# A change to a kernel

A Trainium2 kernel in raw Bass. Each change is traced through the code before it is run; then its result is given, and at the end why.

## The inputs

From the reference program:

~~~python
kernel_name = 'mk_xattn_ffn_d1_seqx_r4_0ca18f'
~~~

The reference program's inputs, by name, type and shape:

~~~text
x: float32 [16, 128, 1024]
ctx_4096: float32 [16, 128, 1024]
L0_xattn_Wq: float32 [512, 128]
L0_xattn_Wk: float32 [512, 128]
L0_xattn_Wv: float32 [512, 128]
L0_xattn_Wo: float32 [128, 512]
L0_xattn_bo: float32 [128]
L0_xattn_g: float32 [1, 128, 1]
L0_ffn_Wq: float32 [64, 1024]
L0_ffn_Wr: float32 [48, 64]
L0_ffn_aux_keys: float32 [256, 64]
L0_ffn_aux_values: float32 [256, 1024]
L0_ffn_Wvd: float32 [64, 1024]
L0_ffn_Wvu: float32 [1024, 64]
L0_ffn_Wu1: float32 [256, 1024]
L0_ffn_bu1: float32 [256]
L0_ffn_Wu2: float32 [1, 256]
L0_ffn_bu2: float32 [1]
L0_ffn_gate_w1: float32 []
L0_ffn_gate_bias: float32 []
L0_ffn_log_rel: float32 [256]
~~~

## The kernel

This version passes the check below. Parts that the changes do not touch are left out, as marked.

~~~python
import concourse.bass as bass
from concourse import mybir
from contextlib import ExitStack
F32 = mybir.dt.float32
F32R = mybir.dt.float32r
ALU = mybir.AluOpType
ACT = mybir.ActivationFunctionType
AX = mybir.AxisListType.X
P = 128
B = 16
C = 128
N = 1024
H, DH = 8, 64
HD = H * DH
T = HD // P
J = N // P
HALF = N // 2
PAIR = 2 * H
EARLY = 8
YB = 4
BY_VECTOR = (4, 8, 12, 13, 14, 15)
BLK = 32
QUAD = P // BLK
MOVED = 16 * QUAD * QUAD
LN_EPS = 1e-5
NORM_FLOOR = 1e-24
BOT, RDIM, NSLOT, TOPK, VB = 64, 48, 256, 8, 64
UH = N // 4
UQ = UH + BOT
FAR = 3.0e38
TAU_LOW, TAU_HIGH, EARLY_EXIT = 0.5, 2.0, 0.05
def wait(engine, sem, value):
    if value > 0:
        engine.wait_ge(sem, value)
def place(h):
    return (h % 2) * (H // 2) + h // 2
def attention_ffn_kernel(nc, x, ctx_rows, ctx_cols, WqT_raw, WkT_raw, Wv_rows, WoT_rows, bo_row, g_col, Wuq_cols,
# ... lines 38 to 40 left out
    with ctx:
        def sb(name, shape, dt=F32, scope=ctx):
            return scope.enter_context(nc.sbuf_tensor(name, shape, dt))
        def sem(name):
            return ctx.enter_context(nc.semaphore(name))
# ... lines 46 to 52 left out
        VV = sb("VV", [P, NSLOT // P, P])
        with ExitStack() as whole:
            scoreB = sb("scoreB", [P, 2 * NSLOT], scope=whole)
        score_lo = sb("score_lo", [P, 2 * NSLOT], F32R)
# ... lines 57 to 59 left out
        o_sb = sb("o_sb", [P, 2, J, C])
# ... lines 61 to 71 left out
        l2 = sb("l2", [P, J])
        rn = sb("rn", [P, J])
# ... lines 74 to 78 left out
        l2c = sb("l2c", [P, J])
# ... lines 80 to 87 left out
        kt = sb("kt", [P, T, N], scope=att)
# ... lines 89 to 91 left out
        ekT = sb("ekT", [P, T, QUAD, J * BLK], scope=att)
        ctxT = sb("ctxT", [P, 2, J, C], scope=att)
# ... lines 94 to 101 left out
        valuesT = stage2[:, 0:2 * N].rearrange("p (j s) -> p j s", j=J)
        WvdT = stage2[:, 2 * N:2 * N + HD].rearrange("p (j d) -> p j d", j=J)
        keysT = stage2[0:BOT, 2 * N + HD:2 * N + HD + NSLOT]
        WrT = stage2[0:BOT, 3 * N:3 * N + RDIM]
        Wr_in = stage2[0:RDIM, 3 * N + 64:3 * N + 64 + BOT]
        rkT = stage2[0:RDIM, 3 * N + 256:3 * N + 256 + NSLOT]
        ffn = ExitStack()
        Wuq_in = sb("Wuq_in", [P, J, UQ], scope=ffn)
        WuqT = [sb(f"WuqT{s}", [P, J, UQ], F32R, ffn) for s in ("_hi", "_lo")]
# ... lines 111 to 115 left out
        hT = [sb(f"hT{s}", [P, 2, J, C], F32R, ffn) for s in ("_hi", "_lo")]
        Wu2 = sb("Wu2", [P, UH], scope=ffn)
        units = sb("units", [P, 2, UH], scope=ffn)
        query_hi = sb("query_hi", [P, B, C], F32R, ffn)
# ... lines 120 to 134 left out
        replaced = sb("replaced", [P, NSLOT], scope=ffn)
        score_hi = sb("score_hi", [P, 2 * NSLOT], F32R, ffn)
        logits = sb("logits", [P, 2, NSLOT], scope=ffn)
        nlmax = sb("nlmax", [P, 2], scope=ffn)
        w_sb = sb("w_sb", [P, 2, NSLOT], scope=ffn)
# ... lines 140 to 142 left out
        wT = sb("wT", [P, 2, NSLOT // P, C], scope=ffn)
# ... lines 144 to 155 left out
        ob = ps("ob", [P, HALF])
# ... lines 157 to 159 left out
        def unit_psum(b):
            return gm if b < EARLY else turn[:, b % 2 * HALF:(b % 2 + 1) * HALF]
        def early_step(b, i):
            return 4 * (b - B - 1) + i
        small = [gm[:, :], ob[:, :]]
        w_psum = turn[:, 0:NSLOT]
# ... lines 166 to 168 left out
        def query_psum(b):
            return q_slot[:, b % 2 * HALF:b % 2 * HALF + P] if b >= B - 2 else small[b % 2][:, 0:P]
        def queries(b):
            if b == B:
                return range(B - 2, B)
            return range(2 * (b - EARLY - 1), 2 * (b - EARLY))
# ... lines 175 to 185 left out
        log_rel_in = sem("log_rel_in")
# ... lines 187 to 199 left out
        vv_prod = sem("vv_prod")
        vv_copied = sem("vv_copied")
        rk_prod = sem("rk_prod")
        rk_copied = sem("rk_copied")
        b1_prod = sem("b1_prod")
        score_ready = sem("score_ready")
# ... lines 206 to 214 left out
        ctx_hi_done = sem("ctx_hi_done")
        ctx_lo_done = sem("ctx_lo_done")
        k_prod = sem("k_prod")
        k_max = sem("k_max")
# ... lines 219 to 224 stand in the diff
        g_copied = sem("g_copied")
        m_prod = sem("m_prod")
        mt_copied = sem("mt_copied")
        mt_biased = sem("mt_biased")
# ... lines 229 to 263 left out
        hT_hi_done = sem("hT_hi_done")
        hT_lo_done = sem("hT_lo_done")
# ... lines 266 to 268 left out
        rows_T = sem("rows_T")
        query_hi_done = sem("query_hi_done")
        query_done = sem("query_done")
        score_split = sem("score_split")
# ... lines 273 to 295 left out
        y_ready = sem("y_ready")
        y_last = sem("y_last")
        block = ctx.enter_context(nc.Block())
        PERIODS = B + 3
# ... lines 300 to 305 stand in the diff
                wait(sp, ctx_hi_done, b)
                wait(sp, ctx_lo_done, b)
                sp.dma_start(ctx_in[:, :], ctx_rows[b]).then_inc(ctx_loaded, 16)
            def load_ctxT(b):
                wait(sp, g_prod, 2 * (b - 1))
                sp.dma_start(ctxT[:, b % 2, :, :], ctx_cols[b]).then_inc(ctxT_in[b % 2], 16)
            def load_x(b):
                sp.dma_start(X[:, b, :], x[b]).then_inc(x_in[b % 2], 16)
            def move_k(b, half):
# ... lines 315 to 321 stand in the diff
            sp.dma_start(WkT_in, WkT_raw).then_inc(k_weights_in, 16)
            load_ctx(0)
            load_x(0)
            sp.dma_start(WqT_in, WqT_raw).then_inc(q_weights_in, 16)
            sp.dma_start(Wv_in, Wv_rows).then_inc(head_weights_in, 16)
            sp.dma_start(WoT_in, WoT_rows).then_inc(head_weights_in, 16)
# ... lines 328 to 330 left out
            sp.dma_start(ident[:, :], identity).then_inc(ident_in, 16)
            sp.dma_start(bo_bc[:, :], bo_row.broadcast_to([P, C])).then_inc(side_in, 16)
            sp.dma_start(g_in[:, :], g_col).then_inc(side_in, 16)
            load_ctxT(1)
            for b in range(B):
                if 2 <= b + 1 < B:
                    load_x(b + 1)
                move_k(b, 0)
                if b >= 2:
                    load_ctxT(b)
                if 2 <= b + 2 < B:
# ... lines 342 to 348 stand in the diff
            sp.wait_ge(g_prod, 2 * B)
            sp.wait_ge(m_prod, B)
            for src, dst in ((Wu2_row.broadcast_to([P, UH]), Wu2[:, :]),
                             (bu2_row.broadcast_to([P, 1]), bu2[:, :]),
                             (gate_w_row.broadcast_to([P, 1]), gate_w[:, :]),
                             (gate_b_row.broadcast_to([P, 1]), gate_b[:, :])):
                sp.dma_start(dst, src).then_inc(ffn_in, 16)
            sp.dma_start(WvuT_in[:, :], WvuT_raw).then_inc(wvu_in, 16)
            for b in range(B):
                if b in BY_VECTOR:
                    for n, cols in enumerate(last_parts(b)):
                        sp.wait_ge(y_last, own(b) + n)
                        sp.dma_start(out[b][:, cols], y_out[:, b % YB, cols]).then_inc(out_stored[b % YB], 16)
                else:
                    sp.wait_ge(y_ready, own(b))
                    sp.dma_start(out[b], y_out[:, b % YB, :]).then_inc(out_stored[b % YB], 16)
            for k in range(YB):
                sp.wait_ge(out_stored[k], 16 * (B // YB + (k == YB - 1)))
        @block.tensor
        def _(pe):
# ... lines 369 to 372 left out
            def k_tile(b, i):
                pe.wait_ge(ctx_lo_done, b + 1)
                wait(pe, k_exp, 4 * b + i - (b == 0))
                for n in range(2):
                    cols = slice(n * HALF, (n + 1) * HALF)
                    last = product(k_psum(b, i)[:, cols], [w[:, i * P:(i + 1) * P] for w in WkT],
                                   [ctx_hi[:, b % 2, cols], ctx_lo[:, b % 2, cols]])
                last.then_inc(k_prod, 1)
            def q_pair(b, i):
                pe.wait_ge(x_split, b + 1)
                wait(pe, q_sub, 4 * b + i)
                for n in range(2):
                    rows = slice((2 * i + n) * P, (2 * i + n + 1) * P)
                    last = product(q_slot[:, n * HALF:(n + 1) * HALF],
                                   [xn_hi[:, b % 2, rows], xn_lo[:, b % 2, rows]], [w[:, :] for w in WqT])
                last.then_inc(q_prod, 1)
            def q_turn(b, i):
                pe.wait_ge(q_mul, 4 * b + i + 1)
                for t in range(T):
                    for n in range(2):
                        last = nc.tensor.transpose(turn[:, (2 * t + n) * P:(2 * t + n + 1) * P],
                                                   qs_sb[:, i % 2, n * HALF + t * P:n * HALF + (t + 1) * P],
                                                   ident[:, :])
# ... lines 396 to 402 stand in the diff
                cols = slice(half * 2 * P, (half + 1) * 2 * P)
                for j in js:
                    last = nc.tensor.matmul(gm[:, cols], ctxT[:, b % 2, j, :], ekT[:, 2 * half:2 * half + 2, :, j * BLK:(j + 1) * BLK],
                                            start=(j == 0), stop=(j == J - 1))
                if js[-1] == J - 1:
                    last.then_inc(g_prod, 1)
            def m_product(b):
                pe.wait_ge(g_copied, b + 1)
                for h in range(H):
                    r = DH * (h % 2)
                    last = nc.tensor.matmul(gm[r:r + DH, (h // 2) * C:(h // 2 + 1) * C],
                                            g_sb[:, h * DH:(h + 1) * DH], U[:, place(h), :], start=True, stop=True)
                last.then_inc(m_prod, 1)
            def o_pair(b, i):
                pe.wait_ge(q_copied, 4 * b + i + 1)
                if i == 0:
                    pe.wait_ge(mt_biased, b + 1)
                    if b == 0:
                        pe.wait_ge(score_ready, 2)
                if i % 2 == 0:
                    wait(pe, o_copied, 2 * b + i // 2)
                for j in (2 * i, 2 * i + 1):
                    for t in range(T):
                        last = nc.tensor.matmul(ob[:, (j % 4) * C:(j % 4 + 1) * C],
                                                q_hd[:, t, j * P:(j + 1) * P], mt_sb[:, b % 2, t, :],
                                                start=(t == 0), stop=(t == T - 1))
                last.then_inc(o_prod, 1)
            def o_turn(b):
                pe.wait_ge(o_scaled, b + 1)
                for j in range(J):
                    last = nc.tensor.transpose(turn[:, j * P:(j + 1) * P], o_sb[:, b % 2, j, :], ident[:, :])
                last.then_inc(o_T, 1)
            def head_products():
                pe.wait_ge(head_weights_in, 16 * 2)
                for h in range(H):
                    r = DH * (h % 2)
# ... lines 439 to 451 stand in the diff
                pe.wait_ge(rk_copied, 1)
                nc.tensor.matmul(ob[0:BOT, 0:NSLOT], Wr_in, rkT, start=True, stop=True).then_inc(b1_prod, 1)
            def h_transpose(b, k):
                pe.wait_ge(h_done, b + 1)
                wait(pe, hT_hi_done, b - 1)
                wait(pe, hT_lo_done, b - 1)
                for j in range(J):
                    last = nc.tensor.transpose(slot[k][:, j * P:(j + 1) * P], hbuf[:, k, j * P:(j + 1) * P],
                                               ident[:, :])
                last.then_inc(h_T, 1)
            def hidden_products(b, k):
                pe.wait_ge(hT_hi_done, b + 1)
                pe.wait_ge(hT_lo_done, b + 1)
                before = b if b < EARLY else b - 1
# ... lines 466 to 468 left out
                for j in range(J):
                    for n, (a, c) in enumerate(((0, 0), (1, 0), (0, 1))):
                        last = nc.tensor.matmul(dst[:, 0:UQ], hT[a][:, k, j, :], WuqT[c][:, j, :],
                                                start=(j == 0 and n == 0), stop=(j == J - 1 and n == 2))
                last.then_inc(units_prod, 1)
            def query_transpose(b, k):
                pe.wait_ge(rows_copied, max(b, EARLY - 1) + 1)
                wait(pe, query_done, b - 1)
                nc.tensor.transpose(query_psum(b), q_rows[:, b, :], ident[:, :]).then_inc(rows_T, 1)
# ... lines 478 to 486 stand in the diff
                        [score_hi[:, :], score_lo[:, :]]).then_inc(scores, 1)
            def hidden_step(b):
                if b == EARLY + 5:
                    pe.wait_ge(logsum_done, 1)
                    pe.wait_ge(query_done, 2 * (b - EARLY - 1))
# ... lines 492 to 496 left out
                if b < B:
                    if b == 0:
                        pe.wait_ge(mt_copied, B)
                        pe.wait_ge(wuq_hi, 1)
# ... lines 501 to 509 stand in the diff
                    if b == EARLY + 1:
                        pe.wait_ge(units_biased, EARLY)
                        pe.wait_ge(o_copied, 2 * B)
                        pe.wait_ge(query_ones, 1)
                    if b == EARLY + 5:
# ... lines 515 to 520 stand in the diff
                    for n in range(2, 4):
                        score(n)
            copies = {q_turn: (q_copied, 4), o_turn: (x1_done, 1)}
            used = []
# ... lines 525 to 528 left out
                used.append((user, copies[user][1] * b + i + 1))
            pe.wait_ge(k_weights, 2)
            for b in range(PERIODS):
                p, o, e = b - 1, b - 2, b - 3
# ... lines 533 to 538 stand in the diff
                            pe.wait_ge(u_done, 1)
                            pe.wait_ge(ident_in, 16)
                        take_turn(q_turn, qb, qi)
                        q_turn(qb, qi)
                    if has(p):
                        if p == 0 and i == 0:
# ... lines 545 to 559 stand in the diff
                    if has(e) and i == 2:
                        take_turn(o_turn, e)
                        o_turn(e)
                    if has(o):
                        o_pair(o, i)
# ... lines 565 to 572 stand in the diff
                        h_transpose(0, 0)
                    if early_step(b, i) >= 0:
                        hidden_step(early_step(b, i))
            for b in range(EARLY, B + 1):
                hidden_step(b)
            def w_transpose(b, k):
                pe.wait_ge(w_done, b + 1)
                wait(pe, wT_copied, b)
                for s in range(NSLOT // P):
                    last = nc.tensor.transpose(w_psum[:, s * C:(s + 1) * C], w_sb[:, k, s * P:(s + 1) * P],
                                               ident[:, :])
                last.then_inc(w_T, 1)
            def z_product(b, k):
                pe.wait_ge(wT_copied, b + 1)
                wait(pe, z_split, b)
                for s in range(NSLOT // P):
                    last = nc.tensor.matmul(z_psum, VV[:, s, :], wT[:, k, s, :], start=(s == 0),
                                            stop=(s == NSLOT // P - 1))
                last.then_inc(z_prod, 1)
            def f_product(b, k):
                pe.wait_ge(z_split, b + 1)
                if b == 0:
                    pe.wait_ge(logits_ready, 2)
                if b == 1:
                    pe.wait_ge(query_done, B)
                if b >= 2:
                    pe.wait_ge(y_last if b - 2 in BY_VECTOR else f_scaled, own(b - 2))
                for n in range(2):
                    cols = slice(n * HALF, (n + 1) * HALF)
                    nc.tensor.matmul(slot[k][:, cols], zT[:, k, :], WvuT_hi[:, cols], start=True, stop=False)
                    last = nc.tensor.matmul(slot[k][:, cols], zT[:, k, :], WvuT_lo[:, cols], start=False, stop=True)
                last.then_inc(f_prod, 1)
            pe.wait_ge(units_biased, B)
            pe.wait_ge(rows_copied, B)
            pe.wait_ge(wvu_hi, 1)
            pe.wait_ge(wvu_lo, 1)
# ... lines 609 to 620 stand in the diff
                act.wait_ge(ctx_loaded, 16 * (b + 1))
                wait(act, k_prod, 4 * (b - 1))
                nc.scalar.copy(ctx_hi[:, b % 2, :], ctx_in[:, :]).then_inc(ctx_hi_done, 1)
            def x_layernorm(b):
# ... lines 625 to 629 left out
            def x_high(b):
                act.wait_ge(x_norm, b + 1)
                wait(act, q_prod, 4 * (b - 1))
                nc.scalar.copy(xn_hi[:, b % 2, :], xn[:, :]).then_inc(x_hi, 1)
            def k_exponential(b, i):
                act.wait_ge(k_max, 4 * b + i + 1)
                wait(act, k_T, 4 * b + i - 1)
                wait(act, krec_done, b - 1)
                nc.scalar.activation(ek[:, i % 2, :], k_psum(b, i)[:, :], ACT.Exp, bias=nkm[:, i:i + 1],
                                     accum_out=ksum[:, b % 2, i:i + 1]).then_inc(k_exp, 1)
            def g_copy(b):
                act.wait_ge(g_prod, 2 * (b + 1))
                wait(act, m_prod, b)
                nc.scalar.copy(g_sb[:, :], gm[:, :]).then_inc(g_copied, 1)
# ... lines 644 to 646 left out
            def q_copy(b, i):
                act.wait_ge(q_T, 4 * b + i + 1)
                wait(act, o_prod, 4 * (b - 1) + i + 1)
                nc.scalar.copy(q_hd[:, :, 2 * i * P:2 * (i + 1) * P],
                               turn[:, :].rearrange("p (t n) -> p t n", t=T)).then_inc(q_copied, 1)
            def o_copy(b, half):
                act.wait_ge(o_prod, 4 * b + 2 * (half + 1))
                wait(act, o_T, b - 1)
                wait(act, l2_sum, 2 * b)
                nc.scalar.copy(o_sb[:, b % 2, 4 * half:4 * half + 4, :],
                               ob[:, :].rearrange("p (j c) -> p j c", c=C)).then_inc(o_copied, 1)
            def o_square(b, half):
                act.wait_ge(o_copied, 2 * b + half + 1)
                wait(act, rn_pow, b)
                wait(act, o_T, b)
                for j in range(4 * half, 4 * half + 4):
                    last = nc.scalar.activation(o_sb[:, (b + 1) % 2, j, :], o_sb[:, b % 2, j, :], ACT.Square,
                                                accum_out=l2[:, j:j + 1])
                last.then_inc(l2_sum, 1)
            def mt_scale(b):
# ... lines 667 to 669 left out
                for t in range(T):
                    last = nc.scalar.mul(mt_sb[:, b % 2, t, :], gm[:, t * C:(t + 1) * C], kscale[:, t:t + 1])
                last.then_inc(mt_copied, 1)
# ... lines 673 to 678 left out
            def hT_high(b, k):
                act.wait_ge(h_T, b + 1)
                wait(act, units_prod, b - 1)
                nc.scalar.copy(hT[0][:, k, :, :], slot[k][:, :].rearrange("p (j c) -> p j c", j=J)).then_inc(hT_hi_done, 1)
            def unit_gelu(b, k):
                act.wait_ge(units_biased, b + 1)
                nc.scalar.activation(units[:, k, :], units[:, k, :], ACT.Gelu_apprx_tanh).then_inc(gelu_done, 1)
            def unit_sum(b, k):
# ... lines 687 to 692 stand in the diff
                    act.wait_ge(m_prod, B)
                    hT_high(0, 0)
                if b + 1 < B:
                    hT_high(b + 1, (b + 1) % 2)
                if has(b - 1):
                    unit_gelu(b - 1, (b - 1) % 2)
                if b + 2 < B:
                    h_scale(b + 2, b % 2)
# ... lines 701 to 708 stand in the diff
                nc.scalar.copy(weights[0][:, :], raw).then_inc(done, 1)
# ... lines 710 to 716 stand in the diff
                    if i == 0 and has(o):
                        mt_scale(o)
                    if i == 0 and has(e):
                        o_copy(e, 1)
                    if i == 2 and has(o):
                        o_copy(o, 0)
# ... lines 723 to 731 stand in the diff
                        if qb == 0 and qi == 0:
                            act.wait_ge(k_weights, 2)
                            act.wait_ge(q_weights, 2)
                        q_copy(qb, qi)
                    if i == 0 and has(e):
                        o_square(e, 1)
                    if i == 3 and has(o):
                        o_square(o, 0)
# ... lines 740 to 764 stand in the diff
                    if b == B and i == 2:
                        act.wait_ge(wuq_in, 16)
# ... lines 767 to 773 stand in the diff
                        hidden_step(early_step(b, i))
            for b in range(EARLY, B + 1):
                hidden_step(b)
            def softmax_exp(b, k):
# ... lines 778 to 781 left out
            def wT_copy(b, k):
                act.wait_ge(w_T, b + 1)
                wait(act, z_prod, b - 1)
                nc.scalar.copy(wT[:, k, :, :].rearrange("p s c -> p (s c)"), w_psum).then_inc(wT_copied, 1)
            def zT_copy(b, k):
                act.wait_ge(z_prod, b + 1)
                wait(act, f_prod, b - 1)
                nc.scalar.copy(zT[:, k, :], z_psum).then_inc(z_copied, 1)
# ... lines 790 to 794 left out
            for i in range(1, B + 2):
                if has(i - 1):
# ... lines 797 to 803 left out
                if has(i - 4) and i - 4 not in BY_VECTOR:
                    f_scale(i - 4, i % 2)
                if has(i - 2):
                    zT_copy(i - 2, i % 2)
                if i == 2:
# ... lines 809 to 814 stand in the diff
        def _(pool):
            def ctx_low(b):
                pool.wait_ge(ctx_hi_done, b + 1)
                nc.gpsimd.tensor_tensor(ctx_lo[:, b % 2, :], ctx_in[:, :], ctx_hi[:, b % 2, :].bitcast(F32),
                                        ALU.subtract).then_inc(ctx_lo_done, 1)
# ... lines 820 to 826 left out
            def x_low(b):
                pool.wait_ge(x_hi, b + 1)
                nc.gpsimd.tensor_tensor(xn_lo[:, b % 2, :], xn[:, :], xn_hi[:, b % 2, :].bitcast(F32),
                                        ALU.subtract).then_inc(x_split, 1)
# ... lines 831 to 840 left out
            def norm_scale(b):
# ... lines 842 to 844 left out
                nc.gpsimd.tensor_tensor(rn[:, :], l2c[:, :], half_neg[:, 0:J], ALU.pow).then_inc(rn_pow, 1)
                pool.wait_ge(rn_pow, b + 1)
                nc.gpsimd.tensor_tensor(o_sb[:, b % 2, :, :], o_sb[:, b % 2, :, :],
                                        rn[:, :].unsqueeze(2).broadcast_to([P, J, C]), ALU.mult).then_inc(o_scaled, 1)
# ... lines 849 to 855 left out
                nc.gpsimd.tensor_tensor(X[:, b, :], X[:, b, :], hbuf[:, b % 2, :], ALU.add).then_inc(y_done, 1)
            nc.gpsimd.memset(half_neg[:, :], -0.5).then_inc(consts, 1)
            nc.gpsimd.memset(ones[:, :], 1.0).then_inc(consts, 1)
# ... lines 859 to 872 stand in the diff
                p, o, e = b - 1, b - 2, b - 3
                for i in range(4):
                    if i == 0 and has(o):
                        mt_bias(o)
                    qb, qi = (p, i - 1) if i else (o, 3)
                    if has(qb):
# ... lines 879 to 881 left out
                    if i == 0 and has(e - 1):
                        rstd2_pow(e - 1)
                    if i == 1 and b > 0 and has(b + 1):
                        ctx_low(b + 1)
                    if i == 1 and has(e):
                        norm_scale(e)
                    if i == 3 and 0 < b < B:
# ... lines 889 to 895 stand in the diff
            rstd2_pow(B - 1)
            def output_scale(b):
                pool.wait_ge(wrec_done, b // 2 + 1)
                pool.wait_ge(gate_done, 1)
                nc.gpsimd.tensor_tensor(oscale[:, b:b + 2, :], wrec[:, b:b + 2, :], gate[:, b:b + 2, :],
# ... lines 901 to 906 stand in the diff
                                            ALU.subtract).then_inc(wvu_lo, 1)
            output_scale(0)
            for b in range(B):
# ... lines 910 to 917 left out
        def _(dve):
            V = nc.vector
# ... lines 920 to 931 left out
                                       ALU.mult).then_inc(x_nb, 1)
            def k_maximum(b, i):
                dve.wait_ge(k_prod, 4 * b + i + 1)
# ... lines 935 to 941 stand in the diff
                V.reciprocal(krec[:, :], ksum[:, b % 2, :]).then_inc(krec_done, 1)
                dve.wait_ge(krec_done, b + 1)
                wait(dve, mt_copied, b)
                V.tensor_scalar_mul(kscale[:, :], krec[:, :], float(DH) ** -0.5).then_inc(kscale_done, 1)
            def q_shift(b, i):
# ... lines 947 to 953 left out
                V.tensor_tensor(qs_sb[:, i % 2, :].rearrange("p (m d) -> p m d", d=DH), q,
                                qm[:, :].unsqueeze(2).broadcast_to([P, PAIR, DH]), ALU.subtract).then_inc(q_sub, 1)
# ... lines 956 to 980 left out
            def hT_low(b, k):
                dve.wait_ge(hT_hi_done, b + 1)
                wait(dve, units_prod, b - 1)
                V.tensor_tensor(hT[1][:, k, :, :], slot[k][:, :].rearrange("p (j c) -> p j c", j=J),
                                hT[0][:, k, :, :].bitcast(F32), ALU.subtract).then_inc(hT_lo_done, 1)
            def unit_bias(b, k):
                dve.wait_ge(units_prod, b + 1)
                wait(dve, learned_done, b - 1)
# ... lines 989 to 1009 stand in the diff
            def log_mean():
                dve.wait_ge(logtotal, 1)
                V.tensor_scalar(logmean[:, :], logtotal_psum, 1.0 / (B * C), 1e-6, ALU.mult, ALU.add).then_inc(normv_step, 1)
# ... lines 1013 to 1035 left out
            def top_max(b):
                dve.wait_ge(scores, b + 1)
                V.max(top8[:, b % 2, :], score_psum(b)[:, 0:NSLOT]).then_inc(top_step, 1)
            def top_replace(b):
                dve.wait_ge(top_step, 2 * b + 1)
                wait(dve, masked, b)
                V.match_replace(replaced[:, :], top8[:, b % 2, :], score_psum(b)[:, 0:NSLOT], FAR).then_inc(top_step, 1)
            def top_logits(b):
                dve.wait_ge(top_step, 2 * b + 2)
                wait(dve, w_done, b - 1)
                V.scalar_tensor_tensor(logits[:, b % 2, :], replaced[:, :], FAR, score_psum(b)[:, NSLOT:2 * NSLOT],
                                       ALU.subtract, ALU.add).then_inc(masked, 1)
# ... lines 1048 to 1051 left out
            def weight_reciprocal(b):
                dve.wait_ge(w_done, b + 2)
                V.reciprocal(wrec[:, b:b + 2, :], wsum[:, b:b + 2, :]).then_inc(wrec_done, 1)
            def z_low(b, k):
                dve.wait_ge(z_copied, b + 1)
                V.tensor_tensor(zT[VB:P, k, :], z_psum[VB:P, :], zT[VB:P, k, :].bitcast(F32),
                                ALU.subtract).then_inc(z_split, 1)
# ... lines 1059 to 1063 left out
                for cols in last_parts(b):
                    V.scalar_tensor_tensor(y_out[:, b % YB, cols], slot[k][:, cols], oscale[:, b, :], X[:, b, cols],
                                           ALU.mult, ALU.add).then_inc(y_last, 1)
            def hidden_step(b):
# ... lines 1068 to 1100 stand in the diff
                    logit_max(2)
            def weights_low(weights, raw, done):
                dve.wait_ge(done, 1)
                V.tensor_tensor(weights[1][:, :], raw, weights[0][:, :].bitcast(F32), ALU.subtract).then_inc(done, 1)
            weights_low(WkT, WkT_in, k_weights)
            dve.wait_ge(ctx_hi_done, 1)
            V.tensor_tensor(ctx_lo[:, 0, :], ctx_in[:, :], ctx_hi[:, 0, :].bitcast(F32),
                            ALU.subtract).then_inc(ctx_lo_done, 1)
# ... lines 1109 to 1121 stand in the diff
                        q_reciprocal(qb, qi)
                    if i == 0 and 0 < b < B:
                        x_statistics(b)
                    if i == 1:
                        if has(p):
# ... lines 1127 to 1129 left out
                        if has(e - 1):
                            scale_bias(e - 1)
                    if has(p):
                        q_shift(p, i)
                    if i == 2 and has(e):
                        residual(e)
                    if i == 3 and has(e):
# ... lines 1137 to 1141 left out
                    if b == B and i == 3:
                        dve.wait_ge(wuq_hi, 1)
                        V.tensor_tensor(WuqT[1][:, :, :], Wuq_in[:, :, :], WuqT[0][:, :, :].bitcast(F32),
                                        ALU.subtract).then_inc(wuq_lo, 1)
# ... lines 1146 to 1148 left out
            for n, src in enumerate((bu2, gate_w, gate_b)):
                last = V.tensor_scalar_mul(half3[:, n:n + 1], src[:, :], 0.5)
            last.then_inc(half3_done, 1)
# ... lines 1152 to 1154 left out
            for b in range(EARLY, B + 1):
                if b == EARLY + 1:
                    dve.wait_ge(wvu_in, 16)
                    V.tensor_copy(WvuT_hi[:, :], WvuT_in[:, :]).then_inc(wvu_hi, 1)
                if b == EARLY + 4:
                    dve.wait_ge(logv_done, 1)
                    V.reduce_sum(logsum[:, :], logv[:, :], AX).then_inc(logsum_done, 1)
# ... lines 1162 to 1189 stand in the diff
INPUTS = ["x", "ctx_4096", "L0_xattn_Wq", "L0_xattn_Wk", "L0_xattn_Wv", "L0_xattn_Wo", "L0_xattn_bo", "L0_xattn_g",
          "L0_ffn_Wq", "L0_ffn_Wr", "L0_ffn_aux_keys", "L0_ffn_aux_values", "L0_ffn_Wvd", "L0_ffn_Wvu",
          "L0_ffn_Wu1", "L0_ffn_bu1", "L0_ffn_Wu2", "L0_ffn_bu2", "L0_ffn_gate_w1", "L0_ffn_gate_bias",
          "L0_ffn_log_rel"]
def layouts(a):
# ... lines 1195 to 1200 left out
    return {
        "x": a["x"],
        "ctx_rows": ctx,
        "ctx_cols": ctx.reshape(B, C, QUAD, J, BLK).transpose(0, 2, 4, 3, 1).reshape(B, P, J, C),
# ... lines 1205 to 1237 left out
~~~

## The check

Each version is built for the chip and then run in the instruction-level simulator with its race detector on. The run must end, and the outputs must be finite and agree with the reference within bounds. A version can fail by a data race, a semaphore race, a deadlock, NaN or inf, wrong values, a read of memory that it has not written, or a refusal by the build. The simulator fills memory that was never written with NaN and refuses most reads of bytes that still belong to an earlier tile.

## Change 1, to the kernel above

~~~diff
--- before.py
+++ after.py
@@ -219,6 +219,7 @@
         k_exp = sem("k_exp")
         k_T = sem("k_T")
         k_moved = [sem(f"k_moved{k}") for k in range(2)]
+        k_moved_first = [sem(f"k_moved_first{k}") for k in range(2)]
         krec_done = sem("krec_done")
         kscale_done = sem("kscale_done")
         g_prod = sem("g_prod")
@@ -300,6 +301,8 @@
         TABLES, FFN_DMAS = 5, 5
         def has(b):
             return 0 <= b < B
+        def moved(b):
+            return MOVED * b - MOVED // 2 if b else 0
         @block.sync
         def _(sp):
             def load_ctx(b):
@@ -315,7 +318,7 @@
                 sp.wait_ge(k_T, 4 * b + 2 * half + 2)
                 wait(sp, g_prod, 2 * (b - 1) + half + 1)
                 for q in range(QUAD):
-                    for a in range(QUAD):
+                    for a in range(QUAD // 2 if b == 0 else QUAD):
                         sp.dma_start(ekT[q * BLK:(q + 1) * BLK, 2 * half:2 * half + 2, a, :],
                                      kt[a * BLK:(a + 1) * BLK, 2 * half:2 * half + 2,
                                         q * J * BLK:(q + 1) * J * BLK]).then_inc(k_moved[half], 16)
@@ -342,7 +345,7 @@
                     load_ctx(b + 2)
                 move_k(b, 1)
             for half in range(2):
-                sp.wait_ge(k_moved[half], MOVED * B)
+                sp.wait_ge(k_moved[half], moved(B))
             sp.dma_start(Wuq_in[:, :, :], Wuq_cols).then_inc(wuq_in, 16)
             sp.dma_start(bu1[:, :], bu1_row.broadcast_to([P, UH])).then_inc(ffn_in, 16)
             sp.wait_ge(q_prod, 4 * B)
@@ -396,7 +399,9 @@
                 last.then_inc(q_T, 1)
             def g_part(b, half, js):
                 if js[0] == 0:
-                    pe.wait_ge(k_moved[half], MOVED * (b + 1))
+                    pe.wait_ge(k_moved[half], moved(b + 1))
+                    if b == 0:
+                        pe.wait_ge(k_moved_first[half], MOVED // 2)
                     if half == 0:
                         pe.wait_ge(ctxT_in[b % 2], 16 * (b // 2 + 1))
                         wait(pe, mt_copied, b)
@@ -439,13 +444,13 @@
                     last = nc.tensor.matmul(turn[:, place(h) * C:(place(h) + 1) * C], Wv_in[r:r + DH, h // 2, :],
                                             WoT_in[r:r + DH, h // 2, :], start=True, stop=True)
                 last.then_inc(u_prod, 1)
-            def value_products():
+            def value_products(s):
                 pe.wait_ge(table_in, 16 * TABLES)
-                for s in range(NSLOT // P):
-                    for j in range(J):
-                        last = nc.tensor.matmul(ob[:, s * VB:(s + 1) * VB], valuesT[:, j, s * P:(s + 1) * P],
-                                                WvdT[:, j, :], start=(j == 0), stop=(j == J - 1))
+                for j in range(J):
+                    last = nc.tensor.matmul(ob[:, s * VB:(s + 1) * VB], valuesT[:, j, s * P:(s + 1) * P],
+                                            WvdT[:, j, :], start=(j == 0), stop=(j == J - 1))
                 last.then_inc(vv_prod, 1)
+            def router_product():
                 nc.tensor.matmul(ob[0:RDIM, NSLOT:2 * NSLOT], WrT, keysT, start=True, stop=True).then_inc(rk_prod, 1)
             def score_product():
                 pe.wait_ge(vv_copied, 1)
@@ -478,9 +483,6 @@
             def score(b):
                 pe.wait_ge(query_done, b + 1)
                 pe.wait_ge(score_split, 2)
-                if b < 2:
-                    pe.wait_ge(hT_hi_done, B - 1)
-                    pe.wait_ge(hT_lo_done, B - 1)
                 if b >= 4:
                     pe.wait_ge(masked, b - 1)
                 product(score_psum(b), [query_hi[:, b, :], query_lo[:, b, :]],
@@ -501,9 +503,6 @@
                         pe.wait_ge(wuq_lo, 1)
                     if b == EARLY:
                         pe.wait_ge(x1_done, B)
-                    if b == B - 2:
-                        for n in range(2):
-                            score(n)
                     if b < B - 1:
                         hidden_products(b, b % 2)
                 if b > EARLY:
@@ -515,6 +514,9 @@
                         pe.wait_ge(normv_step, 1)
                     for n in queries(b):
                         query_transpose(n, n % 2)
+                if b == B - 2:
+                    for n in range(2):
+                        score(n)
                 if b == B - 1:
                     hidden_products(b, b % 2)
                     pe.wait_ge(query_done, B - 2)
@@ -533,6 +535,9 @@
                 for i in range(4):
                     if has(b):
                         k_tile(b, i)
+                    if b == 1 and i == 1:
+                        value_products(1)
+                        router_product()
                     qb, qi = (p, i - 2) if i >= 2 else (o, i + 2)
                     if has(qb):
                         if qb == 0 and qi == 0:
@@ -545,15 +550,13 @@
                             pe.wait_ge(q_weights, 2)
                             pe.wait_ge(k_exp, 4)
                         q_pair(p, i)
-                        if p == 0 and i == 1:
-                            g_part(p, 0, range(0, 8))
-                        if p == 0 and i == 3:
-                            g_part(p, 1, range(0, 8))
+                        if p == 0 and i == 0:
+                            value_products(0)
                         if p > 0 and i == 0:
                             g_part(p, 0, range(0, 4))
-                        if p > 0 and i == 1:
-                            g_part(p, 0, range(4, 8))
-                        if p > 0 and i == 2:
+                        if i == 1:
+                            g_part(p, 0, range(4 if p > 0 else 0, 8))
+                        if i == 2:
                             g_part(p, 1, range(0, 8))
                         if i == 3:
                             m_product(p)
@@ -565,8 +568,6 @@
                     if b == 0 and i == 3:
                         head_products()
                     if b == 1 and i == 2:
-                        value_products()
-                    if b == 1 and i == 3:
                         score_product()
                     if b == B and i == 3:
                         pe.wait_ge(k_exp, 4 * B)
@@ -609,12 +610,12 @@
             for i in range(1, B + 3):
                 if 4 <= i + 1 < B:
                     score(i + 1)
-                if has(i - 3):
-                    f_product(i - 3, (i - 3) % 2)
                 if has(i - 2):
                     z_product(i - 2, i % 2)
                 if has(i - 1):
                     w_transpose(i - 1, (i - 1) % 2)
+                if has(i - 3):
+                    f_product(i - 3, (i - 3) % 2)
         @block.scalar
         def _(act):
             def ctx_high(b):
@@ -687,6 +688,10 @@
                 act.wait_ge(gelu_weighted, b + 1)
                 nc.scalar.activation(units[:, k, :], units[:, k, :], ACT.Identity,
                                      accum_out=learned[:, b, :]).then_inc(learned_done, 1)
+            def query_high(b):
+                for n in b:
+                    act.wait_ge(rows_T, n + 1)
+                    nc.scalar.copy(query_hi[:, n, :], query_psum(n)).then_inc(query_hi_done, 1)
             def hidden_step(b):
                 if b == 0:
                     act.wait_ge(q_prod, 4 * B)
@@ -701,8 +706,16 @@
                 if b == EARLY + 3:
                     act.wait_ge(varh_step, 2)
                     nc.scalar.activation(logv[:, :], varh[:, :], ACT.Ln, bias=ones[:, 0:1]).then_inc(logv_done, 1)
+                if b == B - 1:
+                    query_high(queries(b))
                 if 0 < b < B:
                     unit_sum(b - 1, (b - 1) % 2)
+                if b == EARLY + 2:
+                    act.wait_ge(score_ready, 2)
+                    act.wait_ge(log_rel_in, 16 * 2)
+                    nc.scalar.copy(score_hi[:, :], scoreB[:, :]).then_inc(score_split, 1)
+                if EARLY < b < B - 1:
+                    query_high(queries(b))
             for weights, raw, come, done in ((WkT, WkT_in, k_weights_in, k_weights),
                                              (WqT, WqT_in, q_weights_in, q_weights)):
                 act.wait_ge(come, 16)
@@ -710,7 +723,12 @@
                 if weights is WkT:
                     ctx_high(0)
             x_layernorm(0)
+            k_exponential(0, 0)
+            ctx_high(1)
+            k_exponential(0, 1)
             x_high(0)
+            k_exponential(0, 2)
+            k_exponential(0, 3)
             for b in range(PERIODS):
                 p, o, e = b - 1, b - 2, b - 3
                 for i in range(4):
@@ -723,9 +741,9 @@
                     qb, qi = (p, i - 1) if i else (o, 3)
                     if has(qb):
                         q_exponential(qb, qi)
-                    if has(b):
+                    if 0 < b < B:
                         k_exponential(b, i)
-                    if i == 1 and has(b + 1):
+                    if i == 1 and 0 < b and has(b + 1):
                         ctx_high(b + 1)
                     qb, qi = (p, i - 2) if i >= 2 else (o, i + 2)
                     if has(qb):
@@ -740,25 +758,24 @@
                     if i == 1 and 0 < b < B:
                         x_layernorm(b)
                     if i == 2:
-                        if has(p) and p > 0:
+                        if has(p):
                             g_copy(p)
                         if 0 < b < B:
                             x_high(b)
                     if b == 1 and i == 0:
                         act.wait_ge(u_prod, 1)
                         nc.scalar.copy(U[:, :, :].rearrange("p h c -> p (h c)"), turn[:, :]).then_inc(u_done, 1)
-                    if b == 1 and i == 3:
-                        g_copy(0)
-                        act.wait_ge(vv_prod, 1)
+                    if b == 1 and i == 1:
+                        act.wait_ge(vv_prod, NSLOT // P)
+                        act.wait_ge(rk_prod, 1)
                         nc.scalar.copy(VV[:, :, :].rearrange("p s (r d) -> p s r d", d=VB),
                                        ob[:, 0:2 * VB].rearrange("p (s d) -> p s d", d=VB).unsqueeze(2).broadcast_to(
                                            [P, NSLOT // P, P // VB, VB])).then_inc(vv_copied, 1)
-                        act.wait_ge(rk_prod, 1)
                         nc.scalar.copy(rkT, ob[0:RDIM, NSLOT:2 * NSLOT]).then_inc(rk_copied, 1)
                         act.wait_ge(score_zeros, 1)
                         nc.scalar.mul(scoreB[0:BOT, NSLOT:2 * NSLOT], keysT,
                                       float(BOT) ** -0.5).then_inc(score_ready, 1)
-                    if b == 2 and i == 0:
+                    if b == 1 and i == 3:
                         act.wait_ge(b1_prod, 1)
                         nc.scalar.mul(scoreB[0:BOT, 0:NSLOT], ob[0:BOT, 0:NSLOT],
                                       float(RDIM) ** -0.5).then_inc(score_ready, 1)
@@ -767,7 +784,7 @@
                         nc.scalar.copy(WuqT[0][:, :, :], Wuq_in[:, :, :]).then_inc(wuq_hi, 1)
                     if b == B and i == 3:
                         for half in range(2):
-                            act.wait_ge(k_moved[half], MOVED * B)
+                            act.wait_ge(k_moved[half], moved(B))
                         h_scale(0, 0)
                         h_scale(1, 1)
                     if early_step(b, i) >= 0:
@@ -809,6 +826,7 @@
                     act.wait_ge(gate_arg, 1)
                     nc.scalar.activation(gb[:, :], ga[:, :], ACT.Tanh, bias=half3[:, 2:3],
                                          scale=half3[:, 1:2]).then_inc(gate_tanh, 1)
+                    query_high(queries(B))
                 if has(i - 1):
                     wT_copy(i - 1, (i - 1) % 2)
         @block.gpsimd
@@ -859,14 +877,23 @@
             pool.wait_ge(consts, 2)
             nc.gpsimd.memset(scoreB[BOT:P, :], 0.0).then_inc(score_zeros, 1)
             pool.wait_ge(score_zeros, 1)
+            def move_k(half):
+                pool.wait_ge(k_T, 2 * half + 2)
+                for q in range(QUAD):
+                    for a in range(QUAD // 2, QUAD):
+                        nc.gpsimd.dma_start(ekT[q * BLK:(q + 1) * BLK, 2 * half:2 * half + 2, a, :],
+                                            kt[a * BLK:(a + 1) * BLK, 2 * half:2 * half + 2,
+                                               q * J * BLK:(q + 1) * J * BLK]).then_inc(k_moved_first[half], 16)
             rstd_pow(0)
-            x_low(0)
-            ctx_low(1)
             nc.gpsimd.dma_start(valuesT, values_cols).then_inc(table_in, 16)
             nc.gpsimd.dma_start(WvdT, Wvd_cols).then_inc(table_in, 16)
             nc.gpsimd.dma_start(keysT, keysT_raw).then_inc(table_in, 16)
             nc.gpsimd.dma_start(WrT, WrT_raw).then_inc(table_in, 16)
             nc.gpsimd.dma_start(Wr_in, Wr_raw).then_inc(table_in, 16)
+            ctx_low(1)
+            x_low(0)
+            for half in range(2):
+                move_k(half)
             for n in range(2):
                 nc.gpsimd.dma_start(scoreB[BOT:BOT + 1, n * NSLOT:(n + 1) * NSLOT], log_rel_row).then_inc(log_rel_in, 16)
             for b in range(PERIODS):
@@ -889,7 +916,7 @@
                         x_low(b)
                     if b == B and i == 3:
                         for half in range(2):
-                            pool.wait_ge(k_moved[half], MOVED * B)
+                            pool.wait_ge(k_moved[half], moved(B))
                         nc.gpsimd.memset(q_rows[:, :, BOT:P], 1.0).then_inc(query_ones, 1)
                     if early_step(b, i) >= 0:
                         hidden_sum(early_step(b, i))
@@ -901,6 +928,10 @@
                                         ALU.mult).then_inc(oscale_done, 1)
             for b in range(EARLY, B):
                 hidden_sum(b)
+                if b == EARLY + 4:
+                    pool.wait_ge(score_split, 1)
+                    nc.gpsimd.tensor_tensor(score_lo[:, :], scoreB[:, :], score_hi[:, :].bitcast(F32),
+                                            ALU.subtract).then_inc(score_split, 1)
                 if b == EARLY + 2:
                     pool.wait_ge(wvu_hi, 1)
                     nc.gpsimd.tensor_tensor(WvuT_lo[:, :], WvuT_in[:, :], WvuT_hi[:, :].bitcast(F32),
@@ -935,7 +966,9 @@
                 V.tensor_reduce(nkm[:, i:i + 1], k_psum(b, i)[:, :], AX, ALU.max, negate=True).then_inc(k_max, 1)
             def k_turn(b, i):
                 dve.wait_ge(k_exp, 4 * b + i + 1)
-                wait(dve, k_moved[i // 2], MOVED * b)
+                wait(dve, k_moved[i // 2], moved(b))
+                if b == 1:
+                    dve.wait_ge(k_moved_first[i // 2], MOVED // 2)
                 V.transpose(kt[:, i, :], ek[:, i % 2, :]).then_inc(k_T, 1)
             def k_scale(b):
                 dve.wait_ge(k_exp, 4 * (b + 1))
@@ -989,21 +1022,11 @@
                 V.tensor_tensor(units[:, k, :], unit_psum(b)[:, 0:UH], bu1[:, :], ALU.add).then_inc(units_biased, 1)
             def query_rows(b):
                 V.tensor_copy(q_rows[:, b, 0:BOT], unit_psum(b)[:, UH:UQ]).then_inc(rows_copied, 1)
-            def query_split(b):
-                for n in b:
-                    dve.wait_ge(rows_T, n + 1)
-                    V.tensor_copy(query_hi[:, n, :], query_psum(n)).then_inc(query_hi_done, 1)
+            def query_low(b):
                 for n in b:
                     dve.wait_ge(query_hi_done, n + 1)
                     V.tensor_tensor(query_lo[:, n, :], query_psum(n), query_hi[:, n, :].bitcast(F32),
                                     ALU.subtract).then_inc(query_done, 1)
-            def score_halves():
-                dve.wait_ge(score_ready, 2)
-                dve.wait_ge(log_rel_in, 16 * 2)
-                V.tensor_copy(score_hi[:, :], scoreB[:, :]).then_inc(score_split, 1)
-                dve.wait_ge(score_split, 1)
-                V.tensor_tensor(score_lo[:, :], scoreB[:, :], score_hi[:, :].bitcast(F32),
-                                ALU.subtract).then_inc(score_split, 1)
             def unit_weights(b, k):
                 dve.wait_ge(gelu_done, b + 1)
                 V.tensor_tensor(units[:, k, :], units[:, k, :], Wu2[:, :], ALU.mult).then_inc(gelu_weighted, 1)
@@ -1068,33 +1091,31 @@
                 if b == 0:
                     dve.wait_ge(ffn_in, 16 * FFN_DMAS)
                     for half in range(2):
-                        dve.wait_ge(k_moved[half], MOVED * B)
+                        dve.wait_ge(k_moved[half], moved(B))
                     hT_low(0, 0)
                 if b + 1 < B:
                     hT_low(b + 1, (b + 1) % 2)
                 if b == B - 1:
-                    top_replace(1)
-                    query_split(queries(b))
-                    top_logits(1)
+                    top_max(0)
+                    top_replace(0)
+                    query_low(queries(b))
+                    top_max(1)
+                    top_logits(0)
+                if b == B:
+                    top_max(2)
                 if has(b - 1):
                     unit_weights(b - 1, (b - 1) % 2)
-                if b == B - 2:
-                    top_max(0)
-                    top_replace(0)
-                    top_max(1)
-                    top_logits(0)
+                if b == B - 1:
+                    top_replace(1)
                     logit_max(0)
-                if b == B - 1:
+                    top_logits(1)
                     logit_max(1)
                 if b < B:
                     unit_bias(b, b % 2)
                     query_rows(b)
                 if EARLY < b < B - 1:
-                    query_split(queries(b))
-                if b == EARLY + 2:
-                    score_halves()
+                    query_low(queries(b))
                 if b == B:
-                    top_max(2)
                     top_replace(2)
                     top_max(3)
                     top_logits(2)
@@ -1109,13 +1130,17 @@
             x_statistics(0)
             weights_low(WqT, WqT_in, q_weights)
             x_bias(0)
+            k_maximum(0, 0)
+            for i in range(1, 4):
+                k_maximum(0, i)
+                k_turn(0, i - 1)
             for b in range(PERIODS):
                 p, o, e = b - 1, b - 2, b - 3
                 for i in range(4):
                     kb, ki = (b, i - 1) if i else (p, 3)
-                    if has(kb):
+                    if has(kb) and b > 0:
                         k_turn(kb, ki)
-                    if has(b):
+                    if 0 < b < B:
                         k_maximum(b, i)
                     qb, qi = (p, i - 1) if i else (o, 3)
                     if has(qb):
@@ -1162,28 +1187,28 @@
                 if b == EARLY + 5:
                     log_mean()
                 hidden_step(b)
+            top_replace(3)
             gate_argument()
-            top_replace(3)
+            top_logits(3)
             z_low(0, 0)
-            top_logits(3)
             gate_value()
+            weight_reciprocal(0)
             logit_max(3)
-            weight_reciprocal(0)
-            query_split(queries(B))
+            query_low(queries(B))
             top_max(4)
             for i in range(4, B + 3):
                 if i < B:
                     top_replace(i)
+                if has(i - 3):
+                    z_low(i - 3, (i - 3) % 2)
                 if i + 1 < B:
                     top_max(i + 1)
                 if i < B:
                     top_logits(i)
-                if has(i - 3):
-                    z_low(i - 3, (i - 3) % 2)
+                if i % 2 == 0 and i <= B:
+                    weight_reciprocal(i - 2)
                 if i < B:
                     logit_max(i)
-                if i % 2 == 0 and i <= B:
-                    weight_reciprocal(i - 2)
                 if i - 4 in BY_VECTOR:
                     finish(i - 4, i % 2)
             finish(B - 1, (B - 1) % 2)
~~~

### Trace

1. The hunks in order.
- New semaphore pair `k_moved_first`, and `moved(b)`, which is 0 at b=0 and 256b-128 after.
- SP `move_k` issues half of its copies at b=0, and the final waits use `moved(B)`.
- `g_part` waits on both semaphores.
- `value_products(s)` and `router_product` are split; bank `ob`, `vv_prod`.
- `score` loses its `hT_*_done` waits and moves later within hidden step 14.
- PE placement changes for the value products, batch 0's `g_part`, `score_product` and `f_product`.
- ACT gains `query_high`, the `score_hi` copy, batch 0's four exponentials in the prologue, and an earlier `g_copy(0)`.
- Pool gets earlier table DMAs, its own `move_k`, and `score_lo`.
- DVE gets new `k_turn` waits, `query_low`, prologue maxima and turns, and reordered top-k, `z_low` and `weight_reciprocal`.

2. Do the DMA counts match? `MOVED` = 16·4·4 = 256. At b=0 SP issues q in 0..3 with a in 0..1, so 8 copies and 128. Pool issues a in 2..3, also 8 copies and 128 on `k_moved_first[half]`. `moved(1)`=128, `moved(2)`=384, `moved(16)`=3968, which is 128+15·256. No wait exceeds its count.

3. Are kt and ekT ordered against Pool's copies? Pool waits `k_T, 2*half+2` before reading kt. The next writer, `k_turn(1,i)`, waits `k_moved[i//2]`≥128 and `k_moved_first[i//2]`≥128. `g_part(0,half,...)` waits on both before reading ekT. SP's overwrite for b=1 waits `g_prod`≥half+1, hence follows that reader. The later `Wuq_in` load inherits the same chain. Each wait needs its full count, the DMA completion condition.

4. Can the prologue lock up? PE's `k_tile(0,i)` waits `k_exp`≥i-1. DVE runs max0, max1, turn0, max2, turn1, max3, turn2. ACT runs exp0, `ctx_high(1)`, exp1, `x_high(0)`, exp2 (k_T≥1, turn0), exp3 (k_T≥2, turn1). Turn1 needs k_exp≥2 and turn2 needs 3, both available. ACT's `x_layernorm(0)` needs DVE's `x_bias(0)`, which stands before the maxima. In the loop `has(kb) and b > 0` skips only turns 0..2 of batch 0; turn 3 runs at b=1, i=0. At b=16, i=0, turn(15,3) still runs.

5. Does Pool block anybody? `ctx_low(1)` needs `ctx_high(1)`, after exp0. `x_low(0)` needs `x_high(0)`, after exp1. `move_k(1)` needs k_T=4, from DVE's first action at b=1. Nothing printed ahead of that action waits on Pool's later work. SP reaches its `move_k(0,1)` after `load_ctx(2)`, which needs `ctx_lo_done`≥2, already supplied.

6. Table DMAs now precede `x_low(0)`. Could `stage2` share bytes with the raw weights? Its allocation is left out, so this cannot be settled. The views printed from it do not overlap one another, and `value_products` waits `table_in`≥80. No printed line shows a clash.

7. Bank `ob` in batch 1. PE at i=0 writes columns 0:64; at i=1 it writes 64:128, then 256:512. The second group's `start=True` clears the bank's bits, but the first group has already finished, so no sum is lost. ACT waits `vv_prod`≥2 and `rk_prod`≥1 before any read, so no ACT read meets a PE write in the bank. `score_product` at i=2 waits `vv_copied` and `rk_copied`, both from ACT's i=1 block. That block needs only `k_tile(1,1)` and the products after it, so no cycle arises. The second `score_ready` comes at ACT i=3 after `b1_prod`; `o_pair(0,0)` at b=2 waits 2.

8. `g_copy(0)` at i=2 waits `g_prod`≥2. PE now finishes `g_part(0,1)` at i=2, needing copies available from k_T=4, and `k_tile(1,2)` before it needs k_exp≥6, from ACT i=1. `m_product(0)` at i=3 finds `g_copied`=1.

9. Removed waits in `score`: does a score overwrite h in a slot? `score_psum` is left out. The old wait was `hT_hi_done`, `hT_lo_done`≥15. In step 14 the scores now stand after `hidden_products(14, 0)`, whose `pe.wait_ge(hT_hi_done, b + 1)` and its low twin are 15. The same PE stream therefore still holds the guard.

10. Query split across ACT and DVE. For n<14 the banks alternate gm, ob; for 14 and 15 they are two halves of `q_slot`. `query_low` waits `query_hi_done, n+1`, so DVE reads bank n only after ACT left it, while ACT may be on the other bank. PE's next query transpose into the bank waits `query_done, n+1`, after both. Step 9: PE transposes 0,1 after `hidden_products(9)`; ACT copies; DVE subtracts. Step 13: PE waits `query_done`≥8, met in step 12. Step 15: ACT runs `query_high(12,13)` before `unit_sum(14)`, whereas DVE's `unit_weights(14)` follows `query_low(12,13)`. Reversed on ACT this would be circular; as printed it is open.

11. Does `score_lo` on Pool damage scoreB? The `whole` scope closes before `score_lo` is allocated, so the two may coincide. The subtraction is then exact in-place and elementwise. ACT's read of scoreB precedes it by `score_split`≥1, and PE waits 2. ACT itself waits `score_ready` 2 and `log_rel_in` 32. All operands are SBUF, legal for Pool. Pool gets there after `hidden_sum(12)`, before PE needs it in step 14.

12. `top_step` by hand: max0 1, replace0 2, max1 3, logits0 waits 2, replace1 waits 3 and masked 1 and gives 4, logits1 waits 4. Step 16: max2 5, replace2 6, max3 7, logits2 waits 6. The tail's replace3 waits 7 and gives 8; logits3 waits 8. VectorE's strict FIFO keeps these increments in order. `top_max(2)` needs `scores`≥3; PE supplies it in step 15 after `query_done`≥14, from DVE's same step 15.

13. Tail. ACT's `query_high(14,15)` stands at i=2 after the tanh, whose `gate_argument` precedes DVE's first tail wait on that stage. `z_low(0)` needs `zT_copy(0)` earlier at i=2. `weight_reciprocal(0)` needs w_done≥2, whose maxima 0 and 1 were done in step 15. PE i=3: `score(4)` waits masked≥3, `z_product(1)` waits z_split≥1, then `f_product(0)`. ACT's `zT_copy(2)` at i=4 waits f_prod≥1, met. `f_product(1)` at i=4 waits `query_done`≥16, met before DVE's loop.

14. Middle trip i=8: DVE replace8, `z_low(5)` (z_product(5) at PE i=7), max9 (score(9) opens PE i=8, masked≥8 met), logits8, `weight_reciprocal(6)` (w_done≥8, exponential 7, maximum 7 done), then max of logits 8. Last trips: i=16 takes `weight_reciprocal(14)`, i=18 takes `z_low(15)`; PE i=18 runs `f_product(15)`. The exact slot of `softmax_exp` in ACT's loop is left out; printed dependencies need no later maximum.

15. Weighing. No printed fault remains. The riskiest new accesses are Pool's half of the batch 0 move, closed by `dve.wait_ge(k_moved_first[i // 2], MOVED // 2)` and its twin in `g_part`, and the removed slot guard, closed by `hidden_products(14)`. Residual doubt lies in the unseen `stage2` placement and left-out tail lines. The forecast is a pass.

Verdict before the run: it passes the check (chance of passing: 88 in 100).

### Result

The version passed the check. It also gave the right result on a Trainium2 chip.

## Why change 1 passed

A near version deadlocked:

~~~text
DeadlockException: Deadlock detected!
simulate(): machine quiescent with 20 timeline(s) still parked — deadlock:
  core 0 I-4389: parked on SemWait { wait: SyncWait { sync_type: semaphore, id: 199, ant_name: Some("query_done"), wait_mode: sem_ge_imm, wait_value: Some(14), wait_reg: None }, receive_overhead_ns: 12 }
  core 0 I-6136: parked on SemWait { wait: SyncWait { sync_type: semaphore, id: 202, ant_name: Some("gelu_weighted"), wait_mode: sem_ge_imm, wait_value: Some(15), wait_reg: None }, receive_overhead_ns: 8 }
[cut]
~~~

From that version to this one:

~~~diff
--- before.py
+++ after.py
@@ -707,4 +707,6 @@
                     act.wait_ge(varh_step, 2)
                     nc.scalar.activation(logv[:, :], varh[:, :], ACT.Ln, bias=ones[:, 0:1]).then_inc(logv_done, 1)
+                if b == B - 1:
+                    query_high(queries(b))
                 if 0 < b < B:
                     unit_sum(b - 1, (b - 1) % 2)
@@ -713,5 +715,5 @@
                     act.wait_ge(log_rel_in, 16 * 2)
                     nc.scalar.copy(score_hi[:, :], scoreB[:, :]).then_inc(score_split, 1)
-                if EARLY < b < B:
+                if EARLY < b < B - 1:
                     query_high(queries(b))
             for weights, raw, come, done in ((WkT, WkT_in, k_weights_in, k_weights),
~~~

The easiest place to break is hidden step 15, where the query split was divided between ACT and DVE. On DVE, `query_low(queries(b))` stands ahead of `unit_weights(b - 1, (b - 1) % 2)`. It waits `query_hi_done`, now raised by ACT's `query_high`. ACT's `unit_sum(14, ...)` waits `gelu_weighted` 15, which DVE's `unit_weights(14, ...)` supplies. ACT must therefore run `query_high` first in this step, and `if b == B - 1: query_high(queries(b))` before `unit_sum` does that. In the earlier steps both engines put the unit work first, so `if EARLY < b < B - 1` is right there.

The near version had `if EARLY < b < B:` after `unit_sum`. ACT then waited for `gelu_weighted`, DVE for `query_hi_done`, and neither could go on. The message fits: I-6136 is parked on `gelu_weighted` 15, likely ACT's `unit_sum(14)`. I-4389 is parked on `query_done` 14, likely PE's `pe.wait_ge(query_done, B - 2)`, a victim. DVE's own wait is not among the printed lines. The rule, that each engine's waits block what follows in its stream, comes from the code together with the strict FIFO that a skill page gives for ScalarE and VectorE. The passing version also gave the right result on the chip.

The trace in hindsight. Step 10 decided it: it found `query_high(12,13)` ahead of `unit_sum(14)`, which agrees with DVE's order of `query_low(12,13)` ahead of `unit_weights(14)`, and named the reverse as circular, which is the near version's deadlock. Step 7 is false in "needs only `k_tile(1,1)` and the products after it": ACT's i=1 block also waits `score_zeros` 1, raised by Pool's prologue memset, so no cycle follows. Step 6 left the `stage2` allocation open, step 9 the `score_psum` lines, step 11 guessed that `score_lo` may coincide with `scoreB`, and steps 13 and 14 rested on the left-out `softmax_exp` and tail lines. The pass shows no fault from these in the run; it does not show the placements.

To carry over. When part of a two-engine exchange moves to another engine, compare the order of the two exchanges on both engines in every step, above all in a step whose order differs from the rest, as step 15 does here.
